# A change to a kernel

A Trainium2 kernel in raw Bass. Each change is traced through the code before it is run; then its result is given, and at the end why.

## The inputs

The reference program's inputs, by name, type and shape:

~~~text
L0_attn_hidden_states: float32 [2, 2048, 256]
L0_attn_Wq: float32 [256, 256]
L0_attn_bq: float32 [256]
L0_attn_Wk: float32 [256, 256]
L0_attn_bk: float32 [256]
L0_attn_Wv: float32 [256, 256]
L0_attn_bv: float32 [256]
L0_ffn_W_r: float32 [256, 256]
L0_ffn_W_k: float32 [256, 256]
L0_ffn_W_v: float32 [256, 256]
L0_ffn_mu_r: float32 [256]
L0_ffn_mu_k: float32 [256]
~~~

## The kernel

This version passes the check below. Parts that the changes do not touch are left out, as marked.

~~~python
import itertools
from contextlib import ExitStack
import numpy as np
import concourse.bass as bass
from concourse import mybir
F32 = mybir.dt.float32
BF16 = mybir.dt.bfloat16
ALU = mybir.AluOpType
ACT = mybir.ActivationFunctionType
AX = mybir.AxisListType
BATCH, SEQ, DIM = 2, 2048, 256
HEADS, HEAD_DIM = 16, 16
PAIRS = HEAD_DIM // 2
P = 128
CHUNKS = DIM // P
TOK = 512
HALF = SEQ // 2
BLOCKS = SEQ // TOK
TILES = SEQ // P
TPB = TOK // P
ALL_HEADS = BATCH * HEADS
LAST = ALL_HEADS - 1
A_GROUPS = BATCH * BLOCKS
# ... lines 24 to 26 left out
ROWS = sum(reps for _, reps in BAND_GROUPS) * HEAD_DIM
ROWS_M = ROWS + PARTS
VCOLS = 32
SCALE = float(HEAD_DIM) ** -0.5
EPS = 1e-5
DMA = 16
QUAD = 4
QUADS = ALL_HEADS // QUAD
QUAD_ROWS = QUAD * HEAD_DIM
QUAD_STEPS = 6
STACKS = 4
STAGES = 8
UNITS = TILES * BLOCKS
SCORE_BANKS = 3
PV_CREDIT = 2
RING_CREDIT = 2
MAX_UNITS = 2 * TILES
LEAD = 3
EARLY = 2 * LEAD
NEG_CYCLE = TILES - LEAD + 1
CTX_BUFS = 2
R_AHEAD = 2
R_PER_CYCLE = 1
FLIPS = 4 * 4
POOL_BLOCKS = 2
STAT_HEAD, STAT_CYCLE = HEADS + 1, 8
# ... lines 53 to 60 stand in the diff
        yield from (("qk", first, n) for n in range(BLOCKS))
        if b == 0:
            yield from (("v", b, n) for n in range(TILES // 2))
        yield from (("qk", g, n) for g in range(first + 1, first + QUADS // BATCH) for n in range(BLOCKS))
        if b > 0:
            yield from (("v", b, n) for n in range(TILES // 2))
WORK = list(projections())
EARLY_V = BLOCKS + TILES // 2
BEFORE_MAXIMA = EARLY_V + 1
STORED = {(g, n): s for s, (g, n) in enumerate((g, n) for kind, g, n in WORK if kind == "qk" and g > 0)}
def period_ops(h):
    for kt in range(TILES):
        ops = []
        for u in (2 * kt + EARLY, 2 * kt + EARLY + 1):
            if u < MAX_UNITS:
                if h + 1 <= LAST:
                    ops.append(("max", h + 1, u))
                    if u == MAX_UNITS - 1:
# ... lines 79 to 92 left out
def ring_len(ops):
    return sum(kind in ("max", "neg") for kind, _, _ in ops)
# ... lines 95 to 105 left out
def build(nc, x_tok, x_ch, w_qk, b_qk, w_v, b_v, w_rkv, mu, cos_t, sin_t, ident, ident_h, out):
    raw_d = nc.dram_tensor("qk_raw", (QUADS, P, SEQ), F32, kind="Internal").ap()
    with ExitStack() as ctx:
        def sb(name, shape, dt=F32):
            return ctx.enter_context(nc.sbuf_tensor(name, shape, dt))
# ... lines 111 to 114 left out
        v_all = sb("v_all", [P, ALL_HEADS, TILES, HEAD_DIM])
        xz = sb("xz", [P, BATCH * TILES * DIM])
        q_stack = sb("q_stack", [P, STACKS, SEQ], BF16)
        k_stack = sb("k_stack", [P, STACKS, SEQ], BF16)
        probs = sb("probs", [P, 2, BLOCKS, TOK])
        rope = sb("rope", [P, 7 * SEQ])
        ctx_turn = sb("ctx_turn", [P, CTX_BUFS, TILES, VCOLS])
        ctx_part = sb("ctx_part", [P, TILES, HEAD_DIM])
        id32 = sb("id32", [P, P])
        id16 = sb("id16", [P, P], BF16)
        w_qk_s = sb("w_qk_s", [P, CHUNKS, QUADS // BATCH * P])
        w_v_s = sb("w_v_s", [P, CHUNKS, DIM])
        b_qk_s = sb("b_qk_s", [P, QUADS // BATCH + 1])
        b_v_s = sb("b_v_s", [P, DIM])
        w_rkv_s = sb("w_rkv_s", [P, 3, CHUNKS, DIM])
        mu_s = sb("mu_s", [P, 2, CHUNKS])
        mu_c = sb("mu_c", [P, 2, CHUNKS])
        v_aug = sb("v_aug", [P, 2, TILES, VCOLS])
        tile_max = sb("tile_max", [P, 2, TILES, 2])
        neg_max = sb("neg_max", [P, TILES])
        neg_rest = sb("neg_rest", [P, TILES])
        neg_cuts = sb("neg_cuts", [P, PARTS, TILES], BF16)
        neg_rows = sb("neg_rows", [P, P], BF16)
        zeros = sb("zeros", [P, TILES])
        eps_s = sb("eps_s", [P, TILES])
        minus_half = sb("minus_half", [P, TILES])
        recip = sb("recip", [P, CTX_BUFS, TILES])
        stats = sb("stats", [P, BATCH * TILES, 6])
# ... lines 143 to 149 stand in the diff
        cuts = rope[:, 0:3 * SEQ].bitcast(BF16).rearrange("p (b a t) -> p b a t", b=2, a=PARTS)
        raw = rope[:, 3 * SEQ:4 * SEQ]
        swapped = rope[:, 4 * SEQ:5 * SEQ]
        cos_s = rope[:, 5 * SEQ:6 * SEQ]
        sin_s = rope[:, 6 * SEQ:7 * SEQ]
        taken = [0]
        def cut(words):
            a = rope[:, taken[0]:taken[0] + words]
            taken[0] += words
            return a
        mixed = cut(MIXED_BUFS * 2 * CHUNKS * TOK).rearrange("p (b w c t) -> p b w c t", b=MIXED_BUFS, w=2, c=CHUNKS)
        y_ch = cut(2 * CHUNKS * TOK).rearrange("p (b c t) -> p b c t", b=2, c=CHUNKS)
        prev_part = cut(2 * CHUNKS * TOK).rearrange("p (w c t) -> p w c t", w=2, c=CHUNKS)
        gated = cut(TPB * DIM).rearrange("p (t d) -> p t d", t=TPB)
        key_act = cut(2 * CHUNKS * TOK).rearrange("p (b c t) -> p b c t", b=2, c=CHUNKS)
        flipped_y = key_act.rearrange("p b c t -> p b (c t)")
        assert taken[0] <= 7 * SEQ
        free = v_all[:, :, :, :].rearrange("p h t d -> p (h t d)")
        y_first = free[:, 0:BLOCKS * TPB * DIM].rearrange("p (b t d) -> p b t d", b=BLOCKS, t=TPB)
        relu = free[:, 6 * TPB * DIM:7 * TPB * DIM].rearrange("p (c t) -> p c t", c=CHUNKS)
        q_words = q_stack[:, :, :].rearrange("p b t -> p (b t)").bitcast(F32)
        k_words = k_stack[:, :, :].rearrange("p b t -> p (b t)").bitcast(F32)
        gate = q_words[:, 0:GATE_BUFS * TPB * DIM].rearrange("p (b t d) -> p b t d", b=GATE_BUFS, t=TPB)
        y_second = k_words.rearrange("p (b t d) -> p b t d", b=BLOCKS, t=TPB)
        y_blk = [y_half[:, n] for y_half in (y_first, y_second) for n in range(BLOCKS)]
        score_ps = [pb(f"score_ps{i}", [P, TOK]) for i in range(SCORE_BANKS)]
        ring_ps = [pb(f"ring_ps{i}", [P, 2 * TOK]) for i in range(2)]
        pv_ps = pb("pv_ps", [P, TOK])
        proj_ps = (*score_ps, pv_ps)
        ring_halves = [ring[:, c * TOK:(c + 1) * TOK] for ring in ring_ps for c in range(2)]
# ... lines 180 to 182 left out
        r_ps = [ring_ps[n != 1] for n in range(A_GROUPS)]
        final = item(LAST, TILES - 1, BLOCKS - 1)
        key_ps = [tuple(score_ps[(final - back) % SCORE_BANKS][:, :] for back in (2, 1)) for _ in range(A_GROUPS)]
        key_ps[END - 1] = tuple(ring_halves[0:2])
        last_value_ps = (score_ps[final % SCORE_BANKS], ring_halves[0], ring_halves[1], pv_ps)
        value_ps = (score_ps[final % SCORE_BANKS], pv_ps)
        x_in = [sem(f"x_in{i}") for i in range(A_GROUPS)]
        w_first_in = sem("w_first_in")
        b_first_in = sem("b_first_in")
        x_first_in = sem("x_first_in")
        w_qk_in = sem("w_qk_in")
        w_v_in = sem("w_v_in")
        b_v_in = sem("b_v_in")
        tables_in = [sem(f"tables_in{i}") for i in range(2)]
        ident_in = sem("ident_in")
# ... lines 198 to 245 left out
        r_ready = sem("r_ready")
        k_ready = sem("k_ready")
        gate_ready = sem("gate_ready")
# ... lines 249 to 251 left out
        gated_ready = sem("gated_ready")
        z2_ready = sem("z2_ready")
        out_ready = sem("out_ready")
        last_ready = sem("last_ready")
        last_added = sem("last_added")
        shift_ready = sem("shift_ready")
        act_out = sem("act_out")
        out_done = sem("out_done")
        block = ctx.enter_context(nc.Block())
        def after(eng, signal, count):
            if count > 0:
                eng.wait_ge(signal, count)
        def half_of(i):
            return slice(i * HALF, (i + 1) * HALF)
        def block_of(n):
            return slice(n * TOK, (n + 1) * TOK)
        def z_tile(tile):
            return z_all[:, tile % TILES, tile // TILES, :]
        def z_block(n):
            t = n % BLOCKS * TPB
            return z_all[:, t:t + TPB, n // BLOCKS, :]
        @block.sync
        def _(sp):
            def load_x(n):
                b, t = n // BLOCKS, n % BLOCKS * TOK
                sp.dma_start(x_s[:, b, :, t:t + TOK], x_ch[:, :, n * TOK:(n + 1) * TOK].rearrange("c p t -> p c t"))\
                    .then_inc(x_in[n], DMA)
            def load_part(h, part, t):
# ... lines 280 to 282 left out
                first = 0
                for a, reps in BAND_GROUPS:
                    rows = slice(first * HEAD_DIM, (first + reps) * HEAD_DIM)
                    first += reps
                    if a == part:
                        sp.dma_start(q_stack[rows, buf, t], q[:, a:a + 1, :].broadcast_to([HEAD_DIM, reps, t.stop - t.start]))\
                            .then_inc(stack_in[buf], DMA)
                        yield
                    if reps - 1 == part:
                        sp.dma_start(k_stack[rows, buf, t], k[:, 0:reps, :]).then_inc(stack_in[buf], DMA)
                        yield
            def load_stacks(h):
                for part in range(PARTS):
                    yield from load_part(h, part, slice(0, SEQ))
            def store_raw(n):
                _, g, t = WORK[n]
                s = STORED[g, t]
                sp.wait_ge(evacuated, n - BLOCKS + 1)
                sp.dma_start(raw_d[g, :, t * TOK:(t + 1) * TOK], stage[:, s % STAGES, :])\
                    .then_inc(stage_out[s % STAGES], DMA)
            def load_raw(g):
                for n in range(BLOCKS):
                    s = STORED[g, n]
                    sp.wait_ge(stage_out[s % STAGES], (s // STAGES + 1) * DMA)
                if g == 1:
                    sp.wait_ge(low_ready, BLOCKS)
                else:
                    sp.wait_ge(quad_ready, g - 1)
                sp.dma_start(raw, raw_d[g, :, :]).then_inc(raw_in, DMA)
                for e in range(2):
                    sp.dma_start(swapped[e::2, :], raw_d[g, 1 - e::2, :]).then_inc(raw_in, DMA)
            def load_neg(h):
                if h == 0:
                    sp.wait_ge(ring_freed, RING_CREDIT + FIRST_NEG_READ)
                else:
                    sp.wait_ge(exps_done, SCORE_BANKS + neg_item(h) + 1)
                sp.dma_start(q_stack[ROWS:ROWS_M, h % STACKS, :], neg_rows[0:PARTS * TILES, :])\
                    .then_inc(neg_in[h % STACKS], DMA)
            for c, signal in enumerate((x_first_in, x_in[0])):
# ... lines 322 to 327 stand in the diff
                    for _ in load_part(0, part, half_of(i)):
                        pass
            for n in range(BLOCKS, A_GROUPS):
                load_x(n)
            others = (x for h in range(1, QUAD) for x in load_stacks(h))
            for n, (kind, g, t) in enumerate(WORK):
                if kind == "qk" and g > 0:
                    store_raw(n)
                    for _ in range(2):
                        next(others, None)
                    if (g, t) == (1, BLOCKS - 1):
                        load_raw(1)
            load_neg(0)
            sp.wait_ge(evacuated, len(WORK) - BLOCKS)
            for b in range(BATCH):
                sp.dma_start(z_all[:, :, b, :], x_tok[b * SEQ:(b + 1) * SEQ, :].rearrange("(t p) d -> p t d", p=P))\
                    .then_inc(x_tok_in, DMA)
            sp.dma_start(w_rkv_s[:, :, :, :], w_rkv.rearrange("w (c p) n -> p w c n", p=P)).then_inc(c_in, DMA)
            sp.dma_start(mu_s[:, :, :], mu).then_inc(c_in, DMA)
            def land(n):
                sp.wait_ge(flip_ready, (n + 1) * TPB)
                after(sp, edge_ready, n if n > 1 else 0)
                src = flipped_y[:, n % 2, :].rearrange("p (m b t) -> p b m t", m=CHUNKS * TPB, t=VCOLS)
                dst = y_ch[:, n % 2].rearrange("p c (q a t) -> p a (c q) t", q=TPB, t=VCOLS)
                for a in range(P // VCOLS):
                    for b in range(P // VCOLS):
                        sp.dma_start(dst[b * VCOLS:(b + 1) * VCOLS, a], src[a * VCOLS:(a + 1) * VCOLS, b])\
                            .then_inc(y_landed[n], DMA)
            for h in range(LAST):
                load_neg(h + 1)
                if h % QUAD == 0 and 2 + h // QUAD < QUADS:
                    load_raw(2 + h // QUAD)
                if h + STACKS < ALL_HEADS:
                    sp.wait_ge(scores_ready, item(h, TILES - 1, BLOCKS - 1) + 1)
                    sp.wait_ge(quad_ready, (h + STACKS) // QUAD)
                    for _ in load_stacks(h + STACKS):
                        pass
                block, odd = divmod((h + 1 - FLIP_HEAD) * len(FLIP_CYCLES), TPB)
                if not odd and 1 <= block <= POOL_BLOCKS:
                    land(block - 1)
            for n in range(POOL_BLOCKS, BLOCKS):
                land(n)
            out_t = out.rearrange("(t p) d -> p t d", p=P)
            for g in range(A_GROUPS - 1):
# ... lines 372 to 384 stand in the diff
            def project(n):
                kind, a, i = WORK[n]
                bank = banks[n]
                if n >= 3 * BLOCKS:
                    pe.wait_ge(evacuated, n - 2 * BLOCKS + 1)
                elif n >= 2 * BLOCKS:
                    pe.wait_ge(quad0_taken, n - 2 * BLOCKS + 1)
                if kind == "qk":
                    b, t = a * BATCH // QUADS, i * TOK
                    m = a % (QUADS // BATCH) * P
                    if n == 0:
                        pe.wait_ge(w_first_in, DMA)
                        pe.wait_ge(x_first_in, DMA)
                    else:
                        pe.wait_ge(x_in[b * BLOCKS + i], DMA)
                    if (a, i) == (1, 0):
                        pe.wait_ge(w_qk_in, DMA)
                    for c in range(CHUNKS):
                        if n == 0 and c > 0:
                            pe.wait_ge(x_in[0], DMA)
                        for r in range(0, P, VCOLS):
                            mm = pe.matmul(bank[r:r + VCOLS, :], w_qk_s[:, c, m + r:m + r + VCOLS],
                                           x_s[:, b, c, t:t + TOK], start=c == 0, stop=c == CHUNKS - 1)
                else:
                    if (a, i) == (0, 0):
                        pe.wait_ge(w_v_in, DMA)
                    pe.wait_ge(x_in[a * BLOCKS + i // 2], DMA)
                    for k in range(2):
                        t = (2 * i + k) * P
                        for c in range(CHUNKS):
                            for r in range(0, P, VCOLS):
                                mm = pe.matmul(bank[r:r + VCOLS, k * DIM:(k + 1) * DIM],
                                               x_s[:, a, c, t + r:t + r + VCOLS], w_v_s[:, c, :],
                                               start=c == 0, stop=c == CHUNKS - 1, skip_group_check=True)
                mm.then_inc(projected, 1)
            def maximum(k, h, unit):
                pe.wait_ge(ring_freed, k + 1)
                buf, qt, lo = h % STACKS, unit // 2, unit % 2 * 2 * TOK
                if unit == 0:
                    pe.wait_ge(stack_in[buf], stacked(h))
                for c in range(2):
                    for g in range(0, P, VCOLS):
                        mm = pe.matmul(ring_ps[k % 2][g:g + VCOLS, c * TOK:(c + 1) * TOK],
                                       q_stack[0:ROWS, buf, qt * P + g:qt * P + g + VCOLS],
                                       k_stack[0:ROWS, buf, lo + c * TOK:lo + (c + 1) * TOK], start=True, stop=True)
                    if c:
                        mm.then_inc(ring_filled, 1)
                    yield
            def negatives(h, bank):
                pe.wait_ge(neg_cut, h + 1)
                rows = neg_cuts[:, :, :].rearrange("p a t -> p (a t)")
                for g in range(0, PARTS * TILES, VCOLS):
                    top = min(g + VCOLS, PARTS * TILES)
                    mm = pe.matmul(bank[g:top, 0:P], rows[:, g:top], id16[:, :], start=True, stop=True)
                return mm
# ... lines 440 to 446 left out
                        negatives(h, ring_ps[k % 2]).then_inc(ring_filled, 1)
                        k += 1
                        yield
            def pv(h, kt):
                for j in range(BLOCKS):
                    pe.wait_ge(exps_done, SCORE_BANKS + item(h, kt, j) + 1)
                    mm = pe.matmul(pv_ps[j * VCOLS:(j + 1) * VCOLS, :], v_aug[:, h % 2, kt, :],
                                   probs[:, kt % 2, j, :], start=kt == 0, stop=kt == TILES - 1,
                                   skip_group_check=True)
                mm.then_inc(pv_done, 1)
            def turn(n):
                pe.wait_ge(y_ready, n - BLOCKS + 1)
                if n == BLOCKS:
                    pe.wait_ge(gate_ready, R_AHEAD)
                after(pe, y_ch_ready, n - BLOCKS)
                for c in range(CHUNKS):
                    for q in range(TPB):
# ... lines 464 to 480 stand in the diff
                if kt == 1:
                    pe.wait_ge(ring_freed, RING_CREDIT + RING_TOTAL)
# ... lines 483 to 489 stand in the diff
                for kt, ops in enumerate(period_ops(h)):
                    work = ring_ops(ops, k)
                    k += ring_len(ops)
                    if kt == NEG_CYCLE and h < LAST:
                        n = neg_item(h + 1)
                        pe.wait_ge(exps_done, n + 1)
                        negatives(h + 1, score_ps[n % SCORE_BANKS]).then_inc(scores_ready, 1)
                    for j in range(BLOCKS):
                        n = item(h, kt, j)
                        queries = q_stack[0:ROWS_M, h % STACKS, :].rearrange("r (c j t) -> r j c t", j=BLOCKS, t=VCOLS)
                        pe.wait_ge(exps_done, n + 1)
                        for g in range(0, P, VCOLS):
                            mm = pe.matmul(score_ps[n % SCORE_BANKS][g:g + VCOLS, :],
                                           k_stack[0:ROWS_M, h % STACKS, kt * P + g:kt * P + g + VCOLS],
                                           queries[:, j],
                                           start=True, stop=True)
                        mm.then_inc(scores_ready, 1)
# ... lines 507 to 509 left out
                    for _ in work:
# ... lines 511 to 515 left out
                if h == LAST:
                    for _ in first_r:
# ... lines 518 to 531 left out
            pe.wait_ge(ident_in, 2 * DMA)
            pe.wait_ge(evacuated, BLOCKS)
            for k, op in enumerate(op for op in OPENING if op[0] != "cut"):
                for _ in ring_ops([op], k):
# ... lines 536 to 546 left out
            def value(n):
# ... lines 548 to 550 left out
                for q in range(TPB):
                    if q % 2 == 0:
                        after(pe, gated_ready, 2 * n - 1 + q // 2 if n else 0)
                    for c in range(CHUNKS):
                        mm = pe.matmul(value_ps[q // 2][:, q % 2 * DIM:(q % 2 + 1) * DIM],
                                       key_act[:, n % 2, c, q * P:(q + 1) * P], w_rkv_s[:, 2, c, :],
                                       start=c == 0, stop=c == CHUNKS - 1, skip_group_check=True)
                    if q % 2:
                        mm.then_inc(kv_ready, 1)
            def project_key(n):
                pe.wait_ge(mixed_ready, n + 1)
                if n == END - 1:
                    pe.wait_ge(y_ch_ready, BLOCKS)
                elif n == END:
                    pe.wait_ge(relu_ready, CHUNKS * (n - 1))
                else:
                    after(pe, relu_ready, CHUNKS * n)
                for m, o in enumerate(key_ps[n]):
                    for c in range(CHUNKS):
                        mm = pe.matmul(o, w_rkv_s[:, 1, c, m * P:(m + 1) * P], mixed[:, n % MIXED_BUFS, 1, c, :],
                                       start=c == 0, stop=c == CHUNKS - 1)
                mm.then_inc(k_ready, 1)
            def last_value():
                pe.wait_ge(key_ready, END + 1)
                for q in range(TPB):
                    if q % (TPB - 1) == 0:
                        pe.wait_ge(gated_ready, 2 * END - 1 + (q > 0))
                    for c in range(CHUNKS):
                        mm = pe.matmul(last_value_ps[q][:, 0:DIM], key_act[:, END % 2, c, q * P:(q + 1) * P],
                                       w_rkv_s[:, 2, c, :], start=c == 0, stop=c == CHUNKS - 1)
                    mm.then_inc(kv_ready, 1)
            project_key(0)
# ... lines 583 to 612 stand in the diff
                kind, a, i = WORK[n]
                bank = banks[n]
                act.wait_ge(projected, n + 1)
                if kind == "v":
                    dst = v_all[:, a * HEADS:(a + 1) * HEADS, 2 * i:2 * i + 2, :].rearrange("p h t d -> p t h d")
                    ins = act.copy(dst, bank.rearrange("p (t h d) -> p t h d", t=2, d=HEAD_DIM))
                else:
                    q = a % (QUADS // BATCH)
                    s = STORED[a, i]
                    after(act, stage_out[s % STAGES], s // STAGES * DMA)
                    dst = stage[:, s % STAGES, :]
                    ins = act.activation(dst, bank, ACT.Identity, bias=b_qk_s[:, q:q + 1])
                ins.then_inc(evacuated, 1)
            def cut_high(n):
                t = block_of(n)
                act.wait_ge(rot_ready, n + 1)
                act.activation(cuts[:, 0, 0, t], raw[:, t], ACT.Copy).then_inc(high_ready, 1)
            def cut_mid(n):
# ... lines 631 to 663 left out
                act.copy(neg_rows[0:PARTS * TILES, :], score_ps[n % SCORE_BANKS][0:PARTS * TILES, 0:P])\
                    .then_inc(exps_done, 1)
            for h in range(ALL_HEADS):
                period(h)
            def take_turned(n):
                act.wait_ge(y_turned, n - BLOCKS + 1)
                act.wait_ge(edge_ready, n)
                for c in range(CHUNKS):
                    ins = act.copy(y_ch[:, n % 2, c, :], turn_ps[:, c * TOK:(c + 1) * TOK])
                ins.then_inc(y_ch_ready, 1)
                act.wait_ge(y_ch_ready, n - BLOCKS + 1)
                act.wait_ge(mixed_ready, n)
                for w in range(2):
                    for c in range(CHUNKS):
                        ins = act.mul(prev_part[:, w, c, 1:], y_ch[:, n % 2, c, 0:TOK - 1], mu_c[:, w, c:c + 1])
                ins.then_inc(prev_ready, 1)
            def sigmoid(n):
                act.wait_ge(r_ready, n + 1)
# ... lines 682 to 687 stand in the diff
                for c, o in enumerate(key_ps[n]):
                    act.activation(relu[:, c, :], o, ACT.Relu).then_inc(relu_ready, 1)
                after(act, kv_ready, 2 * (n - 1))
                for c in range(CHUNKS):
# ... lines 692 to 699 stand in the diff
                                   scale=rstd2[:, first + q:first + q + 1]).then_inc(act_out, 1)
            act.wait_ge(c_small, 1)
            act.wait_ge(ones_set, 2)
            for landed in y_landed:
                act.wait_ge(landed, FLIPS * DMA)
            for n in range(R_AHEAD):
                sigmoid(n)
            take_key(0)
            for n in range(A_GROUPS - 1):
                if BLOCKS <= n + R_AHEAD + 1 < A_GROUPS:
                    take_turned(n + R_AHEAD + 1)
# ... lines 711 to 719 stand in the diff
            pool.wait_ge(ones_set, 1)
            pool.memset(zeros[:, :], 0.0)
            pool.memset(eps_s[:, :], EPS)
            pool.memset(minus_half[:, :], -0.5)
            pool.memset(v_aug[:, :, :, HEAD_DIM + 1:VCOLS], 0.0)
            pool.memset(v_aug[:, :, :, HEAD_DIM:HEAD_DIM + 1], 1.0).then_inc(ones_set, 1)
            pool.wait_ge(ones_set, 2)
            def lay_v(h):
                if h > 1:
                    pool.wait_ge(pv_done, PV_CREDIT + (h - 1) * TILES)
                d = h % HEADS * HEAD_DIM
                pool.tensor_tensor(v_aug[:, h % 2, :, 0:HEAD_DIM], v_all[:, h],
                                   b_v_s[:, d:d + HEAD_DIM].unsqueeze(1).broadcast_to([P, TILES, HEAD_DIM]), ALU.add)\
                    .then_inc(v_aug_ready, 1)
            def cut_maxima(h):
                pool.wait_ge(neg_ready, h + 1)
                pool.tensor_tensor(neg_cuts[:, 0, :], neg_max[:, :], zeros[:, :], ALU.add).then_inc(neg_step, 1)
                pool.wait_ge(neg_step, h * 3 + 1)
                pool.tensor_tensor(neg_rest[:, :], neg_max[:, :], neg_cuts[:, 0, :], ALU.subtract).then_inc(neg_step, 1)
                pool.wait_ge(neg_step, h * 3 + 2)
                pool.tensor_tensor(neg_cuts[:, 1, :], neg_rest[:, :], zeros[:, :], ALU.add).then_inc(neg_step, 1)
# ... lines 741 to 743 left out
            def add_context(h):
# ... lines 745 to 751 left out
                pool.tensor_tensor(z, z, ctx_part[:, :, :], ALU.add).then_inc(z_ready, 1)
            def turn_quad(g):
                pool.wait_ge(raw_in, 3 * g * DMA)
                pool.tensor_tensor(raw, raw, cos_s, ALU.mult).then_inc(quad_step, 1)
                pool.tensor_tensor(swapped, swapped, sin_s, ALU.mult).then_inc(quad_step, 1)
            def cut_quad_high(g):
                base = (g - 1) * QUAD_STEPS
                pool.wait_ge(quad_step, base + 2)
                pool.tensor_tensor(raw, raw, swapped, ALU.add).then_inc(quad_step, 1)
# ... lines 761 to 775 left out
            def inverse(dst, lo, hi, count, signal):
                pool.wait_ge(moments_ready, count)
                pool.tensor_tensor(dst[:, lo:hi], moments[:, lo:hi, 1], eps_s[:, 0:hi - lo], ALU.add).then_inc(eps_added, 1)
                eps_count[0] += 1
                pool.wait_ge(eps_added, eps_count[0])
                pool.tensor_tensor(dst[:, lo:hi], dst[:, lo:hi], minus_half[:, 0:hi - lo], ALU.pow).then_inc(signal, 1)
            def normalise(n):
                pool.wait_ge(rstd_ready, n + 1)
                for q in range(TPB):
                    tile = n * TPB + q
                    ins = pool.tensor_scalar(y_blk[n][:, q, :], z_tile(tile), moments[:, tile, 0:1],
                                             rstd[:, tile:tile + 1], ALU.subtract, ALU.mult)
                ins.then_inc(y_pool_ready, 1)
            pool.wait_ge(b_v_in, DMA)
# ... lines 790 to 792 left out
            for i in range(2):
                pool.wait_ge(tables_in[i], 2 * DMA)
# ... lines 795 to 800 left out
            pool.wait_ge(x_tok_in, BATCH * DMA)
# ... lines 802 to 808 left out
                    if h % QUAD == 0:
                        turn_quad(g)
                    if h % QUAD == 1:
                        cut_quad_high(g)
                    if h % QUAD == 2:
                        cut_quad_mid(g)
                    if h % QUAD == 3:
                        cut_quad_low(g)
                for n in range(POOL_BLOCKS):
                    if h == STAT_HEAD + (n + 1) * TPB - 1:
                        inverse(rstd, n * TPB, (n + 1) * TPB, (n + 1) * TPB, rstd_ready)
                        normalise(n)
                cut_maxima(h + 2)
            add_context(LAST - 1)
            for n in range(POOL_BLOCKS, BLOCKS):
                inverse(rstd, n * TPB, (n + 1) * TPB, (n + 1) * TPB, rstd_ready)
            add_context(LAST)
            for n in range(BLOCKS, A_GROUPS):
# ... lines 827 to 845 stand in the diff
            def turn_block(n):
                t, bank = block_of(n), banks[n]
                dve.wait_ge(projected, n + 1)
                dve.stream_shuffle(swapped[:, t], bank, [lane ^ 1 for lane in range(32)]).then_inc(swap_ready, 1)
                if n == 0:
                    dve.wait_ge(b_first_in, DMA)
                dve.wait_ge(tables_in[n // 2], 2 * DMA)
                dve.scalar_tensor_tensor(raw[:, t], bank, b_qk_s[:, 0:1], cos_s[:, t], ALU.add, ALU.mult)\
                    .then_inc(quad0_taken, 1)
                dve.wait_ge(swap_ready, n + 1)
                dve.scalar_tensor_tensor(swapped[:, t], swapped[:, t], b_qk_s[:, QUADS // BATCH:], sin_s[:, t],
                                         ALU.add, ALU.mult).then_inc(products, 1)
                dve.wait_ge(quad0_taken, n + 1)
                dve.wait_ge(products, n + 1)
                dve.tensor_tensor(raw[:, t], raw[:, t], swapped[:, t], ALU.add).then_inc(rot_ready, 1)
            def cut_rest(n):
                t = block_of(n)
                dve.wait_ge(high_ready, n + 1)
                dve.tensor_tensor(raw[:, t], raw[:, t], cuts[:, 0, 0, t], ALU.subtract).then_inc(rest_ready, 1)
# ... lines 865 to 919 left out
            def tile_stats(tiles):
                base = stat_count[0]
                stat_count[0] += len(tiles)
                for n, tile in enumerate([*tiles, None]):
                    if tile is not None:
                        dve.bn_stats(stats[:, tile, :], z_tile(tile)).then_inc(stat_step, 1)
# ... lines 926 to 928 left out
            def normalise(n):
                dve.wait_ge(rstd_ready, n + 1)
                for q in range(TPB):
                    tile = n * TPB + q
                    ins = dve.tensor_scalar(y_blk[n][:, q, :], z_tile(tile), moments[:, tile, 0:1],
                                            rstd[:, tile:tile + 1], ALU.subtract, ALU.mult)
                ins.then_inc(y_ready if n >= BLOCKS else y_late_ready, 1)
            def flip(n, q):
                turned = flipped_y[:, n % 2, :].rearrange("p (c q d) -> p q c d", c=CHUNKS, q=TPB)
                dve.transpose(turned[:, q], y_blk[n][:, q, :].rearrange("p (c d) -> p c d", c=CHUNKS))\
# ... lines 939 to 944 left out
            def before_tokens(n):
                dve.wait_ge(y_landed[n], FLIPS * DMA)
                after(dve, mixed_ready, n)
                for w in range(2):
                    for c in range(CHUNKS):
                        ins = dve.tensor_scalar(prev_part[:, w, c, 1:], y_ch[:, n % 2, c, 0:TOK - 1], mu_c[:, w, c:c + 1],
                                                None, ALU.mult)
                ins.then_inc(prev_ready, 1)
            def edge(n):
# ... lines 954 to 956 left out
                else:
                    last_token = y_ch[:, (n + 1) % 2, :, TOK - 1].unsqueeze(1).broadcast_to([P, 2, CHUNKS])
                    dve.tensor_tensor(prev_part[:, :, :, 0], mu_c[:, :, :], last_token, ALU.mult).then_inc(edge_ready, 1)
            def mix(n):
                dve.wait_ge(prev_ready, n + 1)
                dve.wait_ge(edge_ready, n + 1)
                after(dve, k_ready, n - MIXED_BUFS + 1)
                for w in range(2):
                    for c in range(CHUNKS):
                        ins = dve.scalar_tensor_tensor(mixed[:, n % MIXED_BUFS, w, c, :], y_ch[:, n % 2, c, :],
                                                       mu_s[:, w, c:c + 1], prev_part[:, w, c, :],
                                                       ALU.mult, ALU.add)
                ins.then_inc(mixed_ready, 1)
                if n + 1 < A_GROUPS:
                    edge(n + 1)
            def finish(n, half):
                t = slice(2 * half, 2 * half + 2)
                dve.wait_ge(kv_ready, 2 * n + half + 1)
                dve.wait_ge(gate_ready, n + 1)
                dve.tensor_tensor(gated[:, t].rearrange("p t d -> p (t d)"), value_ps[half][:, :],
                                  gate[:, n % GATE_BUFS, t].rearrange("p t d -> p (t d)"), ALU.mult).then_inc(gated_ready, 1)
                dve.wait_ge(gated_ready, 2 * n + half + 1)
                dve.tensor_tensor(z_block(n)[:, t], gated[:, t], y_blk[n][:, t], ALU.add).then_inc(z2_ready, 1)
# ... lines 980 to 987 stand in the diff
                dve.wait_ge(rstd2_ready, inverted)
                for tile in range(lo, hi):
                    ins = dve.tensor_scalar(z_tile(tile), z_tile(tile), moments[:, tile, 0:1],
                                            rstd2[:, tile:tile + 1], ALU.subtract, ALU.mult)
                ins.then_inc(last_ready, 1)
            def period(h):
                k = RING_BASE[h]
                for ops in period_ops(h):
                    ring_reads(ops, k)
                    k += ring_len(ops)
            ring_reads(OPENING, 0)
            for h in range(LAST):
                period(h)
            dve.wait_ge(c_in, 2 * DMA)
            dve.tensor_scalar(mu_c[:, :, :], mu_s[:, :, :], -1.0, 1.0, ALU.mult, ALU.add).then_inc(c_small, 1)
            period(LAST)
            dve.wait_ge(c_small, 1)
# ... lines 1005 to 1013 left out
                normalise(n)
                flip_block(n)
            before_tokens(2)
            mix(2)
            before_tokens(3)
            turn_context(LAST)
            invert_sums(LAST)
            dve.wait_ge(z_ready, ALL_HEADS)
            tile_stats(range(TILES, TILES + 2 * TPB))
            normalise(BLOCKS)
            mix(BLOCKS - 1)
            normalise(BLOCKS + 1)
            for n in range(A_GROUPS - 1):
                for half in range(2):
                    finish(n, half)
                if n == 0:
                    tile_stats(range(TILES + 2 * TPB, BATCH * TILES))
                if BLOCKS + n < A_GROUPS:
# ... lines 1032 to 1061 stand in the diff
    inv = np.power(np.float32(10000.0), np.float32(-2.0) * np.arange(PAIRS, dtype=np.float32) / np.float32(HEAD_DIM))
    ang = np.arange(SEQ, dtype=np.float32)[None, :] * inv.astype(np.float32)[:, None]
    cos, sin = np.cos(ang).astype(np.float32), np.sin(ang).astype(np.float32)
    return (np.tile(np.repeat(cos, 2, axis=0), (P // HEAD_DIM, 1)),
            np.tile(np.stack([-sin, sin], axis=1).reshape(HEAD_DIM, SEQ), (P // HEAD_DIM, 1)))
def kernel(**inputs):
    import concourse.bacc as bacc
    from concourse.bass_utils import run_bass_kernel_spmd
    import ml_dtypes
    x = np.asarray(inputs["L0_attn_hidden_states"]).reshape(BATCH * SEQ, DIM)
    wq, wk, wv = (np.asarray(inputs[f"L0_attn_W{n}"]) for n in "qkv")
    bq, bk, bv = (np.asarray(inputs[f"L0_attn_b{n}"]) for n in "qkv")
    quads = [np.arange(q * QUAD_ROWS, (q + 1) * QUAD_ROWS) for q in range(DIM // QUAD_ROWS)]
    cos_t, sin_t = rotary_tables()
    arrays = {
        "x_tok": x,
        "x_ch": np.ascontiguousarray(x.T).reshape(CHUNKS, P, BATCH * SEQ),
        "w_qk": np.concatenate([w[:, q] for q in quads for w in (wq, wk)], axis=1),
        "b_qk": np.stack([np.concatenate([bq[q], bk[q]]) for q in [*quads, quads[0] ^ 1]], axis=1),
        "w_v": wv,
        "b_v": bv,
        "w_rkv": np.stack([np.asarray(inputs[f"L0_ffn_W_{n}"]).T for n in "rkv"]),
        "mu": np.stack([np.asarray(inputs[f"L0_ffn_mu_{n}"]).reshape(CHUNKS, P) for n in "rk"]).transpose(2, 0, 1),
        "cos_t": cos_t,
        "sin_t": sin_t,
        "ident": np.eye(P, dtype=np.float32),
        "ident_h": np.eye(P, dtype=ml_dtypes.bfloat16),
# ... lines 1089 to 1093 left out
    out = nc.dram_tensor("out", (BATCH * SEQ, DIM), F32, kind="ExternalOutput").ap()
    build(nc, *args, out)
    r = run_bass_kernel_spmd(nc, [arrays], core_ids=[0])
    return r.results[0]["out"].reshape(BATCH, SEQ, DIM)
~~~

## The check

Each version is built for the chip and then run in the instruction-level simulator with its race detector on. The run must end, and the outputs must be finite and agree with the reference within bounds. A version can fail by a data race, a semaphore race, a deadlock, NaN or inf, wrong values, a read of memory that it has not written, or a refusal by the build. The simulator fills memory that was never written with NaN and refuses most reads of bytes that still belong to an earlier tile. The race detector takes semaphore waits and drains, with what follows from them, as order. Queue order serves between TensorE's matmuls and transposes, except in the row-tile case below; on another engine it does not order a compute instruction's write after an earlier compute instruction's read, whatever the distance. It also counts as data races, when nothing orders them, two engines on one PSUM bank and 32-partition quadrant, reads included; two matmuls from different row tiles of one tiling mode into one bank and quadrant; and two Pool instructions in which different Q7 cores both read or both write the same 16 partitions, the cores being counted from each operand's start partition. A wait on an engine's compute instruction covers its earlier compute instructions. Most reads of SBUF or PSUM bytes last written under another tensor's name are refused, padding included.

## Change 1, to the kernel above

~~~diff
--- before.py
+++ after.py
@@ -53,8 +53,9 @@
 FLIP_HEAD, FLIP_CYCLES = HEADS + 8, (6, 10)
 MIXED_BUFS = 3
 GATE_BUFS = 3
-POOL_OUT = A_GROUPS - 2
+POOL_OUT = BLOCKS
 END = A_GROUPS - 1
+LATE = TPB - 2
 def projections():
     for b in range(BATCH):
         first = b * QUADS // BATCH
@@ -143,7 +144,7 @@
         moments = sb("moments", [P, BATCH * TILES, 2])
         rstd = sb("rstd", [P, BATCH * TILES])
         rstd2 = sb("rstd2", [P, BATCH * TILES])
-        shift = sb("shift", [P, TPB + 2])
+        shift = sb("shift", [P, (A_GROUPS - POOL_OUT) * TPB])
         x_s = xz[:, :].rearrange("p (b c t) -> p b c t", b=BATCH, c=CHUNKS)
         z_all = xz[:, :].rearrange("p (t b d) -> p t b d", b=BATCH, d=DIM)
         stage = probs[:, :, :, :].rearrange("p g j t -> p (g j) t")
@@ -322,6 +323,13 @@
                 sp.dma_start(x_s[:, 0, c, 0:TOK], x_ch[c, :, 0:TOK]).then_inc(signal, DMA)
             for n in range(1, BLOCKS):
                 load_x(n)
+            for dst, src, signal in (
+                    (cos_s[:, half_of(1)], cos_t[:, half_of(1)], tables_in[1]),
+                    (sin_s[:, half_of(1)], sin_t[:, half_of(1)], tables_in[1]),
+                    (w_qk_s[:, :, P:], w_qk.rearrange("(c p) m -> p c m", p=P)[:, :, P:], w_qk_in),
+                    (b_v_s[:, :], b_v.partition_broadcast(P), b_v_in),
+                    (id32[:, :], ident, ident_in), (id16[:, :], ident_h, ident_in)):
+                sp.dma_start(dst, src).then_inc(signal, DMA)
             for i in range(2):
                 for part, signal in enumerate((high_ready, mid_ready, low_ready)):
                     sp.wait_ge(signal, 2 * (i + 1))
@@ -372,13 +380,13 @@
                 if g < POOL_OUT:
                     sp.wait_ge(out_ready, g + 1)
                 else:
-                    sp.wait_ge(act_out, TPB)
+                    sp.wait_ge(act_out, (g - POOL_OUT + 1) * TPB)
                 sp.dma_start(out_t[:, g * TPB:(g + 1) * TPB, :], z_block(g))\
                     .then_inc(out_done, DMA)
-            for q, end, signal, count in ((0, 2, act_out, TPB + 2), (2, 3, last_ready, 1), (3, 4, last_ready, 2)):
-                sp.wait_ge(signal, count)
-                sp.dma_start(out_t[:, END * TPB + q:END * TPB + end, :], z_block(END)[:, q:end]).then_inc(out_done, DMA)
-            sp.wait_ge(out_done, DMA * (END + 3))
+            for q in range(LATE, TPB):
+                sp.wait_ge(last_ready, q - LATE + 1)
+                sp.dma_start(out_t[:, END * TPB + q, :], z_block(END)[:, q]).then_inc(out_done, DMA)
+            sp.wait_ge(out_done, DMA * (END + 1 + TPB - LATE))
         @block.tensor
         def _(pe):
             pe.sem_inc(pv_done, PV_CREDIT)
@@ -464,17 +472,18 @@
                         mm = pe.transpose(turn_ps[:, c * TOK + q * P:c * TOK + (q + 1) * P],
                                           y_blk[n][:, q, c * P:(c + 1) * P], id32[:, :])
                 mm.then_inc(y_turned, 1)
-            def project_r(n):
+            def project_r(n, width):
                 pe.wait_ge(mixed_ready, n + 1)
                 if n >= R_AHEAD:
                     pe.wait_ge(gate_ready, 1 if n == R_AHEAD else n)
                 for q in range(TPB):
                     for c in range(CHUNKS):
-                        mm = pe.matmul(r_ps[n][:, q * DIM:(q + 1) * DIM],
-                                       mixed[:, n % MIXED_BUFS, 0, c, q * P:(q + 1) * P],
-                                       w_rkv_s[:, 0, c, :], start=c == 0, stop=c == CHUNKS - 1,
-                                       skip_group_check=True)
-                        if (q, c) == (TPB - 1, CHUNKS - 1):
+                        for g in range(0, P, width):
+                            mm = pe.matmul(r_ps[n][g:g + width, q * DIM:(q + 1) * DIM],
+                                           mixed[:, n % MIXED_BUFS, 0, c, q * P + g:q * P + g + width],
+                                           w_rkv_s[:, 0, c, :], start=c == 0, stop=c == CHUNKS - 1,
+                                           skip_group_check=True)
+                        if c == CHUNKS - 1 and (q == TPB - 1 or n == END and q == 1):
                             mm.then_inc(r_ready, 1)
                         yield
             def beside(kt):
@@ -483,7 +492,7 @@
                 if kt > 0:
                     for _ in itertools.islice(first_r, R_PER_CYCLE):
                         pass
-            first_r = itertools.chain.from_iterable(project_r(n) for n in range(R_AHEAD))
+            first_r = itertools.chain.from_iterable(project_r(n, VCOLS) for n in range(R_AHEAD))
             def period(h):
                 k = RING_BASE[h]
                 pe.wait_ge(neg_in[h % STACKS], (h // STACKS + 1) * DMA)
@@ -583,30 +592,24 @@
             for n in range(END - 2):
                 if BLOCKS <= n + R_AHEAD + 1 < A_GROUPS:
                     turn(n + R_AHEAD + 1)
-                for _ in project_r(n + R_AHEAD):
+                for _ in project_r(n + R_AHEAD, P):
                     pass
                 value(n)
                 project_key(n + 1)
             for n in (END - 2, END - 1):
                 project_key(n + 1)
                 value(n)
-            for _ in project_r(END):
+            for _ in project_r(END, P):
                 pass
             last_value()
         @block.scalar
         def _(act):
-            first = slice(0, P)
             for dst, src, signal in (
-                    (w_qk_s[:, :, first], w_qk.rearrange("(c p) m -> p c m", p=P)[:, :, first], w_first_in),
+                    (w_qk_s[:, :, 0:P], w_qk.rearrange("(c p) m -> p c m", p=P)[:, :, 0:P], w_first_in),
                     (b_qk_s[:, :], b_qk, b_first_in),
                     (cos_s[:, half_of(0)], cos_t[:, half_of(0)], tables_in[0]),
                     (sin_s[:, half_of(0)], sin_t[:, half_of(0)], tables_in[0]),
-                    (w_v_s[:, :, :], w_v.rearrange("(c p) n -> p c n", p=P), w_v_in),
-                    (cos_s[:, half_of(1)], cos_t[:, half_of(1)], tables_in[1]),
-                    (sin_s[:, half_of(1)], sin_t[:, half_of(1)], tables_in[1]),
-                    (w_qk_s[:, :, P:], w_qk.rearrange("(c p) m -> p c m", p=P)[:, :, P:], w_qk_in),
-                    (b_v_s[:, :], b_v.partition_broadcast(P), b_v_in),
-                    (id32[:, :], ident, ident_in), (id16[:, :], ident_h, ident_in)):
+                    (w_v_s[:, :, :], w_v.rearrange("(c p) n -> p c n", p=P), w_v_in)):
                 act.dma_start(dst, src).then_inc(signal, DMA)
             act.wait_ge(b_first_in, DMA)
             def take(n):
@@ -682,6 +685,11 @@
                 after(act, gated_ready, 2 * (n - GATE_BUFS + 1))
                 act.activation(gate[:, n % GATE_BUFS].rearrange("p t d -> p (t d)"), r_ps[n][:, :], ACT.Sigmoid)\
                     .then_inc(gate_ready, 1)
+            def last_sigmoid(half):
+                t = slice(2 * half, 2 * half + 2)
+                act.wait_ge(r_ready, END + half + 1)
+                act.activation(gate[:, END % GATE_BUFS, t].rearrange("p t d -> p (t d)"),
+                               r_ps[END][:, half * TOK:(half + 1) * TOK], ACT.Sigmoid).then_inc(gate_ready, 1)
             def take_key(n):
                 act.wait_ge(k_ready, n + 1)
                 after(act, key_ready, n)
@@ -692,8 +700,9 @@
                     act.wait_ge(relu_ready, CHUNKS * n + c + 1)
                     ins = act.activation(key_act[:, n % 2, c, :], relu[:, c, :], ACT.Square)
                 ins.then_inc(key_ready, 1)
-            def finish_tiles(first, column, count):
-                act.wait_ge(shift_ready, 1 + (column > 0))
+            def finish_tiles(n, count):
+                act.wait_ge(shift_ready, n - POOL_OUT + 1)
+                first, column = n * TPB, (n - POOL_OUT) * TPB
                 for q in range(count):
                     act.activation(z_tile(first + q), z_tile(first + q), ACT.Identity,
                                    bias=shift[:, column + q:column + q + 1],
@@ -711,9 +720,15 @@
                 if n + R_AHEAD < END:
                     sigmoid(n + R_AHEAD)
                 take_key(n + 1)
-            sigmoid(END)
-            finish_tiles(BATCH * TILES - 2 * TPB, 0, TPB)
-            finish_tiles(BATCH * TILES - TPB, TPB, 2)
+                if n > POOL_OUT:
+                    finish_tiles(n - 1, TPB)
+            for half in range(2):
+                last_sigmoid(half)
+            finish_tiles(END - 1, TPB)
+            finish_tiles(END, LATE)
+            act.wait_ge(act_out, (END - POOL_OUT) * TPB + LATE)
+            act.dma_start(out.rearrange("(t p) d -> p t d", p=P)[:, END * TPB:END * TPB + LATE, :], z_block(END)[:, 0:LATE])\
+                .then_inc(out_done, DMA)
         @block.gpsimd
         def _(pool):
             pool.memset(k_stack[ROWS:ROWS_M, :, :], 1.0).then_inc(ones_set, 1)
@@ -827,19 +842,19 @@
                 inverse(rstd, n * TPB, (n + 1) * TPB, (n + 1) * TPB, rstd_ready)
             def invert_out(lo, hi):
                 inverse(rstd2, lo, hi, BATCH * TILES + hi, rstd2_ready)
-            for n in range(END):
+            for n in range(POOL_OUT):
                 invert_out(n * TPB, (n + 1) * TPB)
-                if n >= POOL_OUT:
-                    continue
                 pool.wait_ge(rstd2_ready, n + 1)
                 for tile in range(n * TPB, (n + 1) * TPB):
                     ins = pool.tensor_scalar(z_tile(tile), z_tile(tile), moments[:, tile, 0:1],
                                              rstd2[:, tile:tile + 1], ALU.subtract, ALU.mult)
                 ins.then_inc(out_ready, 1)
+            for n in range(POOL_OUT, END):
+                invert_out(n * TPB, (n + 1) * TPB)
             for q in range(TPB - 1):
                 pool.wait_ge(gated_ready, 2 * END + q + 1)
                 pool.tensor_tensor(z_tile(END * TPB + q), gated[:, q], y_blk[END][:, q], ALU.add).then_inc(last_added, 1)
-            for lo, hi in ((0, 2), (2, 3), (3, 4)):
+            for lo, hi in ((0, LATE), (LATE, 3), (3, 4)):
                 invert_out(END * TPB + lo, END * TPB + hi)
         @block.vector
         def _(dve):
@@ -980,8 +995,9 @@
             def block_stats(n, half):
                 dve.wait_ge(z2_ready, 2 * n + half + 1)
                 tile_stats(range(n * TPB + 2 * half, n * TPB + 2 * half + 2))
-            def shift_out(lo, hi, column, inverted):
+            def shift_out(lo, hi, inverted):
                 dve.wait_ge(rstd2_ready, inverted)
+                column = lo - POOL_OUT * TPB
                 dve.scalar_tensor_tensor(shift[:, column:column + hi - lo], moments[:, lo:hi, 0], -1.0, rstd2[:, lo:hi],
                                          ALU.mult, ALU.mult).then_inc(shift_ready, 1)
             def normalise_out(lo, hi, inverted):
@@ -1032,30 +1048,31 @@
                     mix(BLOCKS + n)
                 for half in range(2):
                     block_stats(n, half)
+                if n >= POOL_OUT:
+                    shift_out(n * TPB, (n + 1) * TPB, n + 1)
                 if BLOCKS + 2 + n < A_GROUPS:
                     normalise(BLOCKS + 2 + n)
             def gate_tile(q):
                 dve.wait_ge(kv_ready, 2 * END + q + 1)
-                dve.wait_ge(gate_ready, END + 1)
+                dve.wait_ge(gate_ready, END + 1 + q // 2)
                 dve.tensor_tensor(gated[:, q], last_value_ps[q][:, 0:DIM],
                                   gate[:, END % GATE_BUFS, q], ALU.mult).then_inc(gated_ready, 1)
             first = END * TPB
             gate_tile(0)
             gate_tile(1)
-            shift_out(first - TPB, first, 0, END)
             dve.wait_ge(last_added, 1)
             tile_stats([first])
             gate_tile(2)
             dve.wait_ge(last_added, 2)
             tile_stats([first + 1])
             gate_tile(3)
+            dve.wait_ge(gated_ready, 2 * END + TPB)
+            dve.tensor_tensor(z_tile(first + 3), gated[:, 3], y_blk[END][:, 3], ALU.add).then_inc(z2_ready, 1)
             dve.wait_ge(last_added, 3)
             tile_stats([first + 2])
-            dve.wait_ge(gated_ready, 2 * END + TPB)
-            dve.tensor_tensor(z_tile(first + 3), gated[:, 3], y_blk[END][:, 3], ALU.add).then_inc(z2_ready, 1)
+            shift_out(first, first + LATE, END + 1)
             dve.wait_ge(z2_ready, 2 * END + 1)
             tile_stats([first + 3])
-            shift_out(first, first + 2, TPB, END + 1)
             normalise_out(first + 2, first + 3, END + 2)
             normalise_out(first + 3, first + 4, END + 3)
 def rotary_tables():
~~~

### Trace

1. Hunks in order.
- Constants: POOL_OUT goes from 6 to 4, END stays 7, and LATE = 2 is new.
- `shift` has (8-4)*4 = 16 columns instead of 6.
- Sync loads: six loads move here from the scalar queue (tables_in[1], w_qk_in, b_v_in, ident_in).
- Sync stores: new act_out thresholds, single-tile tail stores and a rewritten out_done total.
- `project_r`: a `width` argument and a second r_ready increment for END; the call sites change to match.
- Scalar: loads removed, `last_sigmoid`, `finish_tiles(n, count)` inside the loop, and a store from the scalar queue.
- Pool: its output blocks are 0 to 3, while 4 to 6 are only inverted.
- Vector: `shift_out` inside the loop, split gate waits, reordered tail.

2. Moved loads. Does any consumer lose a count? tables_in[1] still gets two DMAs (waits `2 * DMA`), ident_in two (PE waits `2 * DMA`), w_qk_in and b_v_in one each. Every wait is for the full total, so two increments in flight cannot satisfy a partial wait. They sit before the first `sp.wait_ge(signal, 2 * (i + 1))`, so nothing stalls them. The scalar local `first` is gone; `w_qk_s[:, :, 0:P]` is written out, and `finish_tiles` assigns its own `first`.

3. Narrow `project_r`. With width 32, g = 0, 32, 64, 96; each matmul takes 32 stationary columns `q*P+g : q*P+g+32` and writes partitions g to g+31, a legal column-tile start. Could `start=c == 0` wipe a live partial sum? The Trainium skill's PSUM page says a first matmul clears bits over the bank and the quadrants written. For one q, all four quadrants run c=0 and then c=1, and quadrants are independent. Tile q=1 clears the bits of q=0 in the same bank only after q=0 has finished both chunks, and the data stays. All 128 rows are used, so no two row tiles meet in these matmuls. The increment hangs on g=96, the last issued, and matmuls complete in program order. The yield count per (q, c) is unchanged, so `islice(first_r, R_PER_CYCLE)` paces as before.

4. r_ready and gate_ready at the end. Blocks 0 to 6 give r_ready 7. END increments after q=1 (8) and after q=3 (9). `last_sigmoid` waits for END+half+1 = 8 and 9. gate_ready is 7 after sigmoid(6), then 8 and 9. `gate_tile` waits for END+1+q//2: 8 for q=0,1 and 9 for q=2,3. `project_r(7)` waits for gate_ready 7, so sigmoid(6) has left ring_ps[1].

5. Bank conflict at END? r_ps[7] is ring_ps[1], 1024 fp32 wide, hence two 2 KiB banks. Half 0 holds q=0,1 and half 1 holds q=2,3. ScalarE reads half 0 while TensorE writes half 1, so the banks differ. `last_value_ps` uses a score bank, ring_halves[0] and [1] (both ring_ps[0]) and pv_ps, none in ring_ps[1].

6. `last_sigmoid` omits the line `after(act, gated_ready, 2 * (n - GATE_BUFS + 1))`, which for n=7 would be 10. Is gate[7%3=1], last read by finish(4), overwritten too early? Before it, at loop n=6, ScalarE runs take_key(7), with `after(act, kv_ready, 2 * (n - 1))` = 12. kv_ready 12 is the end of value(5), and value(5) waited for gated_ready 2*5-1+1 = 10 at q=2. Thus 10 is reached through PE. A second path exists: finish_tiles(5) waits for shift_ready 2, which VectorE raises after finish(5). The dropped wait is covered.

7. `finish_tiles` against `shift_out`. shift_out runs at n=4, 5, 6 and in the tail: columns 0-3, 4-7, 8-11, and lo=28 gives 12-13, within 16. shift_ready becomes 1, 2, 3, 4; finish_tiles(4,5,6,7) waits for 1, 2, 3, 4. rstd2_ready thresholds are 5, 6, 7 and 8. Pool raises 1 to 4 in the first loop, 5 to 7 in the second, 8 to 10 in the tail; the normalise_out waits of 9 and 10 match. The scalar read of rstd2 is ordered through rstd2_ready, then VectorE, then shift_ready. The in-place write of z follows the bn_stats read, because moments_ready led to rstd2_ready and then shift_ready.

8. Deadlock question: VectorE now blocks at loop n=4 on rstd2_ready 5. Pool needs moments_ready 32+20 = 52, which block_stats(4) produces just before (`[*tiles, None]` gives the loop a trailing pass). Pool blocks 0 to 3 need earlier moments only. ScalarE blocks at n=5 in finish_tiles(4), after take_key(6). VectorE at n=4 needs kv_ready 10 and gate_ready 5. value(4) follows project_r(6), which needs gate_ready 6, raised by ScalarE at n=3. No edge returns to ScalarE after n=5.

9. Next trip: ScalarE n=6 needs k_ready 8. PE project_key(7) needs mixed_ready 8 and relu_ready 2*6 = 12, from take_key(0..5). value(5), issued before it, needs gated_ready 10 from finish(4). finish_tiles(5) then needs finish(5): kv_ready 12, gate_ready 6. PE then runs value(6), project_r(7) and last_value, the last with key_ready 8 and gated_ready 13 and 14 from finish(6). VectorE's shift_out(6) needs rstd2_ready 7, and Pool's second loop gives it before waiting for gated_ready 15. No cycle appears.

10. Tail on VectorE. gate tiles raise gated_ready to 15, 16, 17, 18; the tile 31 add waits for 2*7+4 = 18. The add raises z2_ready to 15, matching `2 * END + 1`. Tiles 28, 29, 30 wait for last_added 1, 2, 3. Stats order 28, 29, 30, 31 gives moments 61 to 64; Pool waits for 62, 63, 64. shift_out(28, 30) waits for rstd2_ready 8, which needs 62, already issued. normalise_out of 31 follows its own stats through rstd2_ready 10. gate_tile's rewrite of gated follows finish(6)'s reads, since block_stats(6) waited for z2_ready 14.

11. Stores. act_out grows by one per tile: 4, 8, 12, 14. Sync waits 4, 8, 12 for g=4, 5, 6; out_ready 1 to 4 serves g=0 to 3. ScalarE waits for (7-4)*4+2 = 14 before its own store, so its writes have completed. Shapes are [P, 2, 256] on both sides; the tail stores are [P, 256] on both. out_done: 7 + 1 + 2 = 10 DMAs, and the final wait is 16*(7+1+2) = 160, the full total across both queues.

12. Forecast: no count, bank or order fault was found. The riskiest new access is the write of gate[1] in `last_sigmoid` without its gated_ready wait; `after(act, kv_ready, 2 * (n - 1))` in take_key(7) closes it. A remaining risk lies in left-out lines, such as the turn_ps definition, but no printed line points to failure. A pass is expected.

Verdict before the run: it passes the check (chance of passing: 88 in 100).

### Result

The version passed the check.

## Why change 1 passed

A near version deadlocked:

~~~text
DeadlockException: Deadlock detected!
simulate(): machine quiescent with 12 timeline(s) still parked — deadlock:
  Core 0: DVE is stuck at I-33832 (TensorScalarPtr, kernel.py:999): rstd2_ready (Sem167) is 7 and must be >= 8. Everything found on this core that adds to it has run; PL I-31013 (TensorTensor, kernel.py:796) is the last in program order.
  Core 0: PE is stuck at I-33849 (EventSemaphore, just after kernel.py:588): barrier_Pool_Activation_PE_DVE_SP_release (Sem97) is 0 and must be >= 1. PL I-33856 (EventSemaphore) would add 4, but comes 1 instruction after I-33855, where PL is stuck.
[cut]
~~~

From that version to this one:

~~~diff
--- before.py
+++ after.py
@@ -855,4 +855,6 @@
                 pool.wait_ge(gated_ready, 2 * END + q + 1)
                 pool.tensor_tensor(z_tile(END * TPB + q), gated[:, q], y_blk[END][:, q], ALU.add).then_inc(last_added, 1)
+            for lo, hi in ((0, LATE), (LATE, 3), (3, 4)):
+                invert_out(END * TPB + lo, END * TPB + hi)
         @block.vector
         def _(dve):
~~~

The easiest break is the count on `rstd2_ready`, now that Pool's inversions are split into two loops and a tail. Each `invert_out` passes `rstd2_ready` to `inverse`, whose closing power instruction adds one. `for n in range(POOL_OUT)` adds 4, `for n in range(POOL_OUT, END)` adds 3, and `for lo, hi in ((0, LATE), (LATE, 3), (3, 4)):` adds the last 3, for 10 in all.

VectorE's tail consumes exactly those three: `shift_out(first, first + LATE, END + 1)` waits for 8, and the two `normalise_out` calls wait for 9 and 10. The near version lacks only that tail loop. Its message says `rstd2_ready (Sem167) is 7 and must be >= 8`, and that everything that adds to it has run, the last being PL I-31013. Seven is 4 + 3, and 8 is the wait in `shift_out`. PE at the barrier is a consequence.

The tail itself forms no cycle. Pool's tail inversions need `moments_ready` 62, 63 and 64. The stats of tiles 28 to 31 give 61 to 64, and each wait on `rstd2_ready` comes after the stats it depends on.

The rule comes from the code and the message: a wait is met only if enough increments are issued, without themselves depending on that wait.

The trace in hindsight. The forecast was right. Steps 7 and 10 decided it: step 7 counts Pool's 4, then 5 to 7, then "8 to 10 in the tail", and step 10 pairs moments 62, 63 and 64 with those inversions. Recounted, these figures hold. Step 8 reads the trailing pass of `tile_stats` as the source of `moments_ready`, although the increment itself is in left-out lines. Step 12 picks a different access as the riskiest, while the near version's run points to the tail count. The pass settles step 12's doubt about left-out lines for the simulator run only; the kernel on a chip is not run.

To carry over. When a loop that increments a semaphore is split by block range, add up the increments of every part against each consumer's threshold, tail waits included. Then check that each tail increment's own inputs are produced before the wait it serves.
